# FFN layer-norm statistics, normalisation and token transpose moved one turn later, with the transpose rehoused in the shared ps_x bank

A Trainium2 kernel in raw Bass, reviewed for correctness before it was run.

## The reference

~~~python
import numpy as np
import jax
import jax.numpy as jnp
def _softmax(x, axis=-1):
    return jax.nn.softmax(x, axis=axis)
def _gelu(x):
    return jax.nn.gelu(x, approximate=True)
def _silu(x):
    return jax.nn.silu(x)
def _sigmoid(x):
    return jax.nn.sigmoid(x)
def _layernorm(x, axis=-1, eps=1e-05):
    m = jnp.mean(x, axis=axis, keepdims=True)
    v = jnp.var(x, axis=axis, keepdims=True)
    return (x - m) / jnp.sqrt(v + eps)
def _scatter_add(tgt, idx, src, axis=0):
    return tgt.at[idx].add(src)
def _segment_sum(src, seg, n):
    return jax.ops.segment_sum(src, seg, n)
kernel_name = 'mk_prb_d1_jaxref_r8_866db7'
def setup_inputs(seed: int=0):
    np.random.seed(seed)
    _w = jnp.asarray
    def _L0_attn_setup():
        import jax, jax.numpy as jnp
        import numpy as np
        B, N, DIM, H, DH = (2, 256, 128, 16, 64)
        INNER = H * DH
        EPS = 1e-12
        MAX_LOG_SCALE = np.log(1.0 / 0.01)
        key = jax.random.key(seed)
        k1, k2, k3, k4 = jax.random.split(key, 4)
        x = jax.random.normal(k1, (B, N, DIM), dtype=jnp.float32)
        w_qkv = jax.random.normal(k2, (DIM, 3 * INNER), dtype=jnp.float32) * DIM ** (-0.5)
        w_out = jax.random.normal(k3, (INNER, DIM), dtype=jnp.float32) * INNER ** (-0.5)
        b_out = jax.random.normal(k4, (DIM,), dtype=jnp.float32) * 0.01
        logit_scale = jnp.full((H, 1, 1), jnp.log(10.0), dtype=jnp.float32)
        return {'x': x, 'w_qkv': w_qkv, 'w_out': w_out, 'b_out': b_out, 'logit_scale': logit_scale}
    _L0_attn_in = _L0_attn_setup()
    def _L0_ffn_setup():
        import jax, jax.numpy as jnp
        import numpy as np
        DIM = 128
        DEPTH = 6
        HEADS = 16
        DIM_HEAD = 64
        WINDOW = 32
        INNER = HEADS * DIM_HEAD
        DIM_INNER = int(DIM * 4 * 2 / 3)
        QK_SCALE = 8.0
        def shift_tokens(t):
            a, s = jnp.split(t, 2, -1)
            s = jnp.pad(s, ((0, 0), (1, 0), (0, 0)))[:, :-1]
            return jnp.concatenate([a, s], -1)
        def l2norm(t):
            return t / jnp.maximum(jnp.linalg.norm(t, axis=-1, keepdims=True), 1e-12)
        def rotate_half(x):
            x1, x2 = jnp.split(x, 2, -1)
            return jnp.concatenate([-x2, x1], -1)
        def rotary_tables(n):
            half = jnp.arange(0, DIM_HEAD, 2, dtype=jnp.float32)
            inv_freq = 1.0 / 10000.0 ** (half / DIM_HEAD)
            t = jnp.arange(n, dtype=jnp.float32)
            freqs = t[:, None] * inv_freq[None, :]
            freqs = jnp.concatenate([freqs, freqs], -1)
            base_scale = (half + 0.4 * DIM_HEAD) / (1.4 * DIM_HEAD)
            power = (t - n // 2) / (WINDOW // 2)
            scale = base_scale[None, :] ** power[:, None]
            scale = jnp.concatenate([scale, scale], -1)
            return (freqs, scale)
        def local_attention(q, k, v):
            b, h, n, d = q.shape
            w = WINDOW
            nw = n // w
            bq = q.reshape(b, h, nw, w, d)
            bk = k.reshape(b, h, nw, w, d)
            bv = v.reshape(b, h, nw, w, d)
            def look(t):
                p = jnp.pad(t, ((0, 0), (0, 0), (1, 0), (0, 0), (0, 0)))
                return jnp.concatenate([p[:, :, :nw], p[:, :, 1:]], axis=3)
            bk2, bv2 = (look(bk), look(bv))
            seq = jnp.arange(n).reshape(nw, w)
            seq_p = jnp.pad(seq, ((1, 0), (0, 0)), constant_values=-1)
            jt = jnp.concatenate([seq_p[:nw], seq_p[1:]], axis=1)
            it = seq[:, :, None]
            jb = jt[:, None, :]
            mask = (it < jb) | (it > jb + w) | (jb == -1)
            sim = jnp.einsum('bhwie,bhwje->bhwij', bq, bk2) * QK_SCALE
            sim = jnp.where(mask, -jnp.finfo(sim.dtype).max, sim)
            attn = jax.nn.softmax(sim, -1)
            out = jnp.einsum('bhwij,bhwje->bhwie', attn, bv2)
            return out.reshape(b, h, n, d)
        def attn_layer(x, Wqkv, qs, ksc, Wo):
            b, n, _ = x.shape
            qkv = x @ Wqkv
            q, k, v = jnp.split(qkv, 3, -1)
            sh = lambda t: t.reshape(b, n, HEADS, DIM_HEAD).transpose(0, 2, 1, 3)
            q, k, v = (sh(q), sh(k), sh(v))
            q = l2norm(q) * qs
            k = l2norm(k) * ksc
            freqs, scale = rotary_tables(n)
            cos, sin = (jnp.cos(freqs), jnp.sin(freqs))
            q = q * cos * scale + rotate_half(q) * sin * scale
            inv = 1.0 / scale
            k = k * cos * inv + rotate_half(k) * sin * inv
            out = local_attention(q, k, v)
            out = out.transpose(0, 2, 1, 3).reshape(b, n, INNER)
            return out @ Wo
        def ffn_layer(x, g, bln, W1, b1, W2, b2):
            mu = x.mean(-1, keepdims=True)
            var = ((x - mu) ** 2).mean(-1, keepdims=True)
            xn = (x - mu) / jnp.sqrt(var + 1e-05) * g + bln
            hg = xn @ W1 + b1
            a, gate = jnp.split(hg, 2, -1)
            return a * jax.nn.gelu(gate, approximate=False) @ W2 + b2
        key = jax.random.key(seed)
        ks = jax.random.split(key, 8)
        B, N = (2, 256)
        init = lambda k, shape: jax.random.normal(k, shape, jnp.float32) * 0.02
        return {'x': jax.random.normal(ks[0], (B, N, DIM), jnp.float32), 'Wqkv': init(ks[1], (DEPTH, DIM, 3 * INNER)), 'q_scale': jnp.ones((DEPTH, DIM_HEAD), jnp.float32), 'k_scale': jnp.ones((DEPTH, DIM_HEAD), jnp.float32), 'Wo': init(ks[2], (DEPTH, INNER, DIM)), 'ln_g': jnp.ones((DEPTH, DIM), jnp.float32), 'ln_b': jnp.zeros((DEPTH, DIM), jnp.float32), 'W1': init(ks[3], (DEPTH, DIM, 2 * DIM_INNER)), 'b1': jnp.zeros((DEPTH, 2 * DIM_INNER), jnp.float32), 'W2': init(ks[4], (DEPTH, DIM_INNER, DIM)), 'b2': jnp.zeros((DEPTH, DIM), jnp.float32)}
    _L0_ffn_in = _L0_ffn_setup()
    _d = {'L0_attn_x': _L0_attn_in['x'], 'L0_attn_w_qkv': _L0_attn_in['w_qkv'], 'L0_attn_w_out': _L0_attn_in['w_out'], 'L0_attn_b_out': _L0_attn_in['b_out'], 'L0_attn_logit_scale': _L0_attn_in['logit_scale'], 'L0_ffn_Wqkv': _L0_ffn_in['Wqkv'], 'L0_ffn_q_scale': _L0_ffn_in['q_scale'], 'L0_ffn_k_scale': _L0_ffn_in['k_scale'], 'L0_ffn_Wo': _L0_ffn_in['Wo'], 'L0_ffn_ln_g': _L0_ffn_in['ln_g'], 'L0_ffn_ln_b': _L0_ffn_in['ln_b'], 'L0_ffn_W1': _L0_ffn_in['W1'], 'L0_ffn_b1': _L0_ffn_in['b1'], 'L0_ffn_W2': _L0_ffn_in['W2'], 'L0_ffn_b2': _L0_ffn_in['b2']}
    _x0 = _d['L0_attn_x']
    _d['L0_attn_x'] = jax.random.normal(jax.random.fold_in(jax.random.key(seed), 1), (8, 512, 128), dtype=_x0.dtype)
    del _x0
    return _d
def reference(L0_attn_x, L0_attn_w_qkv, L0_attn_w_out, L0_attn_b_out, L0_attn_logit_scale, L0_ffn_Wqkv, L0_ffn_q_scale, L0_ffn_k_scale, L0_ffn_Wo, L0_ffn_ln_g, L0_ffn_ln_b, L0_ffn_W1, L0_ffn_b1, L0_ffn_W2, L0_ffn_b2):
    def _L0_attn_ref(x, w_qkv, w_out, b_out, logit_scale):
        import jax, jax.numpy as jnp
        import numpy as np
        B, N, DIM, H, DH = (2, 256, 128, 16, 64)
        INNER = H * DH
        EPS = 1e-12
        MAX_LOG_SCALE = np.log(1.0 / 0.01)
        b, n, dim = x.shape
        h = logit_scale.shape[0]
        qkv = x @ w_qkv
        q, k, v = jnp.split(qkv, 3, axis=-1)
        split_heads = lambda t: t.reshape(b, n, h, -1).transpose(0, 2, 1, 3)
        q, k, v = (split_heads(q), split_heads(k), split_heads(v))
        qn = q / jnp.maximum(jnp.linalg.norm(q, axis=-1, keepdims=True), EPS)
        kn = k / jnp.maximum(jnp.linalg.norm(k, axis=-1, keepdims=True), EPS)
        scale = jnp.exp(jnp.minimum(logit_scale, MAX_LOG_SCALE))
        cos_dots = jnp.einsum('bhid,bhjd->bhij', qn, kn) * scale
        attn = jax.nn.softmax(cos_dots, axis=-1)
        out = jnp.einsum('bhij,bhjd->bhid', attn, v)
        out = out.transpose(0, 2, 1, 3).reshape(b, n, -1)
        return out @ w_out + b_out
    def _L0_ffn_ref(x, Wqkv, q_scale, k_scale, Wo, ln_g, ln_b, W1, b1, W2, b2):
        import jax, jax.numpy as jnp
        import numpy as np
        DIM = 128
        DEPTH = 6
        HEADS = 16
        DIM_HEAD = 64
        WINDOW = 32
        INNER = HEADS * DIM_HEAD
        DIM_INNER = int(DIM * 4 * 2 / 3)
        QK_SCALE = 8.0
        def shift_tokens(t):
            a, s = jnp.split(t, 2, -1)
            s = jnp.pad(s, ((0, 0), (1, 0), (0, 0)))[:, :-1]
            return jnp.concatenate([a, s], -1)
        def l2norm(t):
            return t / jnp.maximum(jnp.linalg.norm(t, axis=-1, keepdims=True), 1e-12)
        def rotate_half(x):
            x1, x2 = jnp.split(x, 2, -1)
            return jnp.concatenate([-x2, x1], -1)
        def rotary_tables(n):
            half = jnp.arange(0, DIM_HEAD, 2, dtype=jnp.float32)
            inv_freq = 1.0 / 10000.0 ** (half / DIM_HEAD)
            t = jnp.arange(n, dtype=jnp.float32)
            freqs = t[:, None] * inv_freq[None, :]
            freqs = jnp.concatenate([freqs, freqs], -1)
            base_scale = (half + 0.4 * DIM_HEAD) / (1.4 * DIM_HEAD)
            power = (t - n // 2) / (WINDOW // 2)
            scale = base_scale[None, :] ** power[:, None]
            scale = jnp.concatenate([scale, scale], -1)
            return (freqs, scale)
        def local_attention(q, k, v):
            b, h, n, d = q.shape
            w = WINDOW
            nw = n // w
            bq = q.reshape(b, h, nw, w, d)
            bk = k.reshape(b, h, nw, w, d)
            bv = v.reshape(b, h, nw, w, d)
            def look(t):
                p = jnp.pad(t, ((0, 0), (0, 0), (1, 0), (0, 0), (0, 0)))
                return jnp.concatenate([p[:, :, :nw], p[:, :, 1:]], axis=3)
            bk2, bv2 = (look(bk), look(bv))
            seq = jnp.arange(n).reshape(nw, w)
            seq_p = jnp.pad(seq, ((1, 0), (0, 0)), constant_values=-1)
            jt = jnp.concatenate([seq_p[:nw], seq_p[1:]], axis=1)
            it = seq[:, :, None]
            jb = jt[:, None, :]
            mask = (it < jb) | (it > jb + w) | (jb == -1)
            sim = jnp.einsum('bhwie,bhwje->bhwij', bq, bk2) * QK_SCALE
            sim = jnp.where(mask, -jnp.finfo(sim.dtype).max, sim)
            attn = jax.nn.softmax(sim, -1)
            out = jnp.einsum('bhwij,bhwje->bhwie', attn, bv2)
            return out.reshape(b, h, n, d)
        def attn_layer(x, Wqkv, qs, ksc, Wo):
            b, n, _ = x.shape
            qkv = x @ Wqkv
            q, k, v = jnp.split(qkv, 3, -1)
            sh = lambda t: t.reshape(b, n, HEADS, DIM_HEAD).transpose(0, 2, 1, 3)
            q, k, v = (sh(q), sh(k), sh(v))
            q = l2norm(q) * qs
            k = l2norm(k) * ksc
            freqs, scale = rotary_tables(n)
            cos, sin = (jnp.cos(freqs), jnp.sin(freqs))
            q = q * cos * scale + rotate_half(q) * sin * scale
            inv = 1.0 / scale
            k = k * cos * inv + rotate_half(k) * sin * inv
            out = local_attention(q, k, v)
            out = out.transpose(0, 2, 1, 3).reshape(b, n, INNER)
            return out @ Wo
        def ffn_layer(x, g, bln, W1, b1, W2, b2):
            mu = x.mean(-1, keepdims=True)
            var = ((x - mu) ** 2).mean(-1, keepdims=True)
            xn = (x - mu) / jnp.sqrt(var + 1e-05) * g + bln
            hg = xn @ W1 + b1
            a, gate = jnp.split(hg, 2, -1)
            return a * jax.nn.gelu(gate, approximate=False) @ W2 + b2
        for i in range(DEPTH):
            x = attn_layer(shift_tokens(x), Wqkv[i], q_scale[i], k_scale[i], Wo[i]) + x
            x = ffn_layer(shift_tokens(x), ln_g[i], ln_b[i], W1[i], b1[i], W2[i], b2[i]) + x
        return x
    x = L0_attn_x
    xn = _layernorm(x, axis=-1)
    x = x + _L0_attn_ref(xn, L0_attn_w_qkv, L0_attn_w_out, L0_attn_b_out, L0_attn_logit_scale) + _L0_ffn_ref(xn, L0_ffn_Wqkv, L0_ffn_q_scale, L0_ffn_k_scale, L0_ffn_Wo, L0_ffn_ln_g, L0_ffn_ln_b, L0_ffn_W1, L0_ffn_b1, L0_ffn_W2, L0_ffn_b2)
    return x
_drawn_inputs = setup_inputs
def setup_inputs(seed=0):
    import zlib
    import numpy as np
    out = dict(_drawn_inputs(seed))
    spreads = {'L0_attn_logit_scale': (2.3025851249694824, 0.6),
     'L0_ffn_q_scale': (1.0, 0.6),
     'L0_ffn_k_scale': (1.0, 0.6),
     'L0_ffn_ln_g': (1.0, 0.6),
     'L0_ffn_ln_b': (0.0, 0.8),
     'L0_ffn_b1': (0.0, 0.8),
     'L0_ffn_b2': (0.0, 0.1)}
    factors = {'L0_attn_b_out': 33.835, 'L0_ffn_W1': 3.659, 'L0_ffn_W2': 3.594}
    for name, (base, spread) in spreads.items():
        noise = np.random.default_rng([zlib.crc32(name.encode()), seed]).standard_normal(out[name].shape)
        drawn = base * np.exp(spread * noise) if base else spread * noise
        out[name] = jnp.asarray(drawn.astype(out[name].dtype))
    for name, factor in factors.items():
        out[name] = (out[name] * factor).astype(out[name].dtype)
    return out
~~~

## The kernel before

This version passed the check below.

Parts that the change does not touch are left out, as marked.

~~~python
from contextlib import ExitStack
import numpy as np
import concourse.bass as bass
from concourse import mybir
P = 128
ALU = mybir.AluOpType
ACT = mybir.ActivationFunctionType
F32 = mybir.dt.float32
I32 = mybir.dt.int32
BF16 = mybir.dt.bfloat16
X = mybir.AxisListType.X
DIM = 128
H, DH = 16, 64
PAIRS = H // 2
INNER = H * DH
WIN = 32
KEYS = 2 * WIN
CST = 3 * 128 + KEYS
SEQ = 512
NU = SEQ // P
NW = P // WIN
QK_SCALE = 8.0
MAX_LOG_SCALE = float(np.log(1.0 / 0.01))
NORM_FLOOR = 1e-24
EPS = 1e-5
FH = int(DIM * 4 * 2 / 3)
CH = [P, P, FH - 2 * P]
NC = len(CH)
ONES_ROW = 96
NEG = -1e30
ROOT_CONSTS = (3.0, 12.0, 768.0)
ROOT_SCALE = 8192.0
RS = 11
RS_POOL = 12
STEPS = PAIRS * NU
NB_ = 8
FOLD = {(0, 3): 0, (1, 0): 1, (1, 2): 2, (1, 3): 3}
class Turn:
    def __init__(self, l, b, c, v, first=False, last=False):
        self.l, self.b, self.c, self.v, self.first, self.last = l, b, c, v, first, last
        self.static = isinstance(b, int)
        self.t = l * (NB_ * NU) + b * NU + c
        self.f1, self.f2 = l * NB_ + b - 1, l * NB_ + b - 2
        self.ahead = v if not self.static or b < NB_ - 1 else 1 - v
    def has(self, k):
# ... lines 46 to 48 left out
        return (not self.first or n >= 0) and (not self.last or n < NB_ * NU)
    def ffn(self, d):
        if not self.static:
            return True
# ... lines 53 to 61 left out
def build(nc, x_in, consts, a_logit, a_bout, a_wqk, a_wv, a_wo, l_wqk, l_wv, l_wo, l_scale, l_w1, l_w2, l_small, out, xd, accd, vd):
    NB = x_in.shape[0]
    L = l_w1.shape[0]
    NBLK = NB * NU
# ... lines 66 to 68 left out
    with ExitStack() as ctx:
        def sb(name, shape, dt=F32):
            return ctx.enter_context(nc.sbuf_tensor(name, shape, dt))
        credits = {}
        def sem(name, credit=0):
            s = ctx.enter_context(nc.semaphore(name))
# ... lines 75 to 134 left out
        fh = sb("fh", [P, NC, SEQ])
        ident = cst[:, 0:P]
        t1 = t12[:, 0:2 * INNER]
        t2 = t12[:, 2 * INNER:4 * INNER]
# ... lines 139 to 154 left out
        xnn = pn[:, 0:SEQ]
        fnt = xnT[:]
        fg = qk[:, 0:SEQ]
        fxn = qk[:, 3 * SEQ:4 * SEQ]
        ps = ctx.enter_context(nc.psum_tensor("ps", [P, 8 * 512], F32))
        def bank(n, w=1):
            return ps[:, 512 * n:512 * (n + w)]
        pool0, pool1, pool2, pool3 = bank(0, 2), bank(2, 2), bank(4, 2), bank(6, 2)
        ps_x = bank(1)
        ps_q, ps_k, ps_v, ps_w = bank(4), bank(5), bank(6), bank(7)
        ps_heads = bank(4, 4).rearrange("p (g c) -> p g c", g=NW)
        ps_o = ps[:, 0:DIM]
        s_ld = sem("s_ld")
# ... lines 168 to 233 left out
        l_xt = sem("l_xt")
        l_xT = sem("l_xT")
        l_pq = sem("l_pq")
        l_pk = sem("l_pk")
# ... lines 238 to 246 left out
        l_tk = sem("l_tk")
        l_qT = sem("l_qT")
        l_kT = sem("l_kT")
        l_s = sem("l_s")
# ... lines 251 to 273 left out
        f_xn = sem("f_xn")
        f_xt = sem("f_xt")
        f_T = sem("f_T")
        f_u = sem("f_u")
        f_g = sem("f_g")
        f_h = sem("f_h")
        f_o = sem("f_o")
        f_x = sem("f_x")
        s_fin = sem("s_fin")
        s_out = sem("s_out")
        def keys(odd, u):
            rows = slice(odd * DH, (odd + 1) * DH)
            return (kpad[rows].rearrange("p (a s) c -> p a s c", s=2)[:, :, odd, WIN + u * P:WIN + (u + 1) * P],
                    pool2[rows].rearrange("p (h c) -> p h c", h=PAIRS))
        def layers(eng, turn):
# ... lines 289 to 332 left out
        def _(sp):
# ... lines 334 to 408 left out
            def turn(s):
# ... lines 410 to 412 left out
                if s.has(4):
                    past(sp, l_y, t + 1)
                    rows = xd[bass.ds(s.batch(1), 1)].rearrange("a n d -> (a n) d")
                    sp.dma_start(xs[:, c], rows[WIN + c * P:WIN + (c + 1) * P]).then_inc(l_xs[c], 16)
                if c == 2 and s.ffn(2) and not s.finishes():
                    sp.wait_ge(s_xd, 32 * (2 * NB + s.f2 + 1))
                if s.has(3):
# ... lines 420 to 438 left out
                if s.turn_of(NB - 1, 0) and not s.last:
                    sp.wait_ge(f_bs, s.l + 1)
                    layer_up(s.l + 1)
                if c == 1 and s.ffn(2):
                    if s.finishes():
                        b = s.batch(-2)
# ... lines 445 to 460 left out
        def _(pool):
# ... lines 462 to 510 left out
                    if a == 3 and not last:
                        token_root(b + 1)
                    if a == 4 and not last:
                        normalize_tokens(b + 1)
                    if a == 5 and not last:
                        copy_batch(b + 1)
            token_root(0)
            pool.wait_ge(s_ld, 16 * 3)
            normalize_tokens(0)
            copy_batch(0)
            all_batches(pool, attend)
            pool.wait_ge(a_acc, NB * PAIRS)
            nc.gpsimd.memset(kpad[:], 0.0).then_inc(s_zero, 1)
            def turn(s):
                c, t = s.c, s.t
                if s.has(1):
                    pool.wait_ge(l_rd, t + 2)
                    past(pool, l_pT, t + 1)
                    nc.gpsimd.tensor_tensor(heads(pn[:], H), heads(es[:], H),
                                            rden[:].unsqueeze(2).to_broadcast([P, H, KEYS]), ALU.mult).then_inc(l_p, 1)
                if s.has(3):
                    pool.wait_ge(l_rq, t + 4)
                    nc.gpsimd.tensor_tensor(t1[:, 0:INNER], t1[:, 0:INNER], t2[:, 0:INNER], ALU.add).then_inc(l_rotq, 1)
                    pool.wait_ge(l_rk, t + 4)
                    nc.gpsimd.tensor_tensor(t1[:, INNER:2 * INNER], t1[:, INNER:2 * INNER], t2[:, INNER:2 * INNER],
                                            ALU.add).then_inc(l_rotk, 1)
                    pool.wait_ge(l_gs, t + 4)
                    newton(pool, l_rs, t + 3, rn[:], ss[:], rt[:], scaled=True)
                if c == 0 and s.ffn(1):
                    n = s.f1
                    pool.wait_ge(f_gs, n + 1)
                    newton(pool, f_rs, n, frn[:], fhalf[:], frt[:])
                    past(pool, f_xt, n)
                    nc.gpsimd.tensor_tensor(heads(fnt, NU), xsh[:], agg[:, :, 0:1].to_broadcast([P, NU, DIM]),
                                            ALU.subtract).then_inc(f_dv, 1)
                    pool.wait_ge(f_dv, n + 1)
                    pool.wait_ge(f_rs, (n + 1) * RS_POOL)
                    nc.gpsimd.tensor_tensor(heads(fnt, NU), heads(fnt, NU), frn[:].unsqueeze(2).to_broadcast([P, NU, DIM]),
                                            ALU.mult).then_inc(f_xn, 1)
            layers(pool, turn)
        @block.scalar
        def _(act):
            act.wait_ge(s_ld, 16 * 3)
            act.activation(mask[:], cst[:, P:P + KEYS].unsqueeze(1).to_broadcast([P, H // 2, KEYS]),
                           ACT.Copy).then_inc(s_mask, 1)
            act.activation(msel[:].rearrange("p a q -> p (a q)"), cst[:, P + KEYS:CST], ACT.Copy).then_inc(s_mask, 1)
            act.wait_ge(s_sc, 1)
            act.activation(sc[:], sc[:], ACT.Exp).then_inc(s_sc, 1)
            act.wait_ge(s_sc, 2)
            act.activation(sc[:], sc[:], ACT.Copy, scale=-1.0).then_inc(s_sc, 1)
            def copy_tokens(b):
                act.wait_ge(a_xt, b + 1)
                act.activation(xnT[:], ps_w, ACT.Copy).then_inc(a_xtsb, 1)
            def exponentials(a, n, j):
                t = n * NU + j
                act.wait_ge(a_mx, t + 1)
                past(act, a_T, t - 3)
                for h in range(2):
                    e = act.activation(eA[:, j, h], bank(j % 2 * 2 + h), ACT.Exp, bias=amx[:, j, h:h + 1], scale=-1.0,
                                       accum_out=aden[:, a % 2, j, h:h + 1])
                e.then_inc(a_e, 1)
            def attend(b, first, last):
                for a, i, has in periods(b, first, last):
                    if has(-1):
                        exponentials(a - 1, i - 1, 3)
                    if has(2):
                        n = i + 2
                        past(act, a_tk, n - 1)
                        for half, src in enumerate((ps_q, ps_k)):
                            act.wait_ge(a_p, n * 2 + half + 1)
                            act.activation(qkA[:, a % 2, 2 * half:2 * half + 2].rearrange("p u c -> p (u c)"), src,
                                           ACT.Copy).then_inc(a_qk, 1)
                    if has(0):
                        exponentials(a, i, 0)
                    if has(2):
                        n = i + 2
                        act.wait_ge(a_v, n + 1)
                        past(act, a_vd[a % 2], (b * (PAIRS // 2) + a // 2 + 1) * 16)
                        act.activation(vA[:, a % 2].rearrange("p k d -> p (k d)"), ps_v, ACT.Copy).then_inc(a_vsb, 1)
                    if a == 5 and not last:
                        copy_tokens(b + 1)
                    if has(1):
                        act.wait_ge(a_tq, i + 2)
                        act.activation(qTA[:, (a + 1) % 2], ps_q, ACT.Copy).then_inc(a_qT, 1)
                        act.wait_ge(a_tk, i + 2)
                        act.activation(kTA[:, (a + 1) % 2], ps_k, ACT.Copy).then_inc(a_kT, 1)
                    if last and a == PAIRS:
                        for q in range(NU):
                            act.wait_ge(s_m, q + 1)
                            act.activation(mhL[0][:, q * 4:(q + 1) * 4].rearrange("p h d -> p (h d)"), bank(q),
                                           ACT.Copy).then_inc(s_msb, 1)
                    if has(-1):
                        n = i - 1
                        act.wait_ge(a_rb, n + 1)
                        past(act, a_ysb, n)
                        act.activation(rB, ps_v, ACT.Copy).then_inc(a_rB, 1)
                    if has(0):
                        exponentials(a, i, 1)
# ... lines 609 to 611 left out
            def copy_y(half, src):
                return act.activation(y[:].rearrange("p h (w q) -> p w h q", w=NW)[:, 2 * half:2 * half + 2],
                                      src.rearrange("p (w h q) -> p w h q", w=2, h=H), ACT.Copy)
            def gelu(n, c, layer):
                if c == 0:
                    act.wait_ge(f_bs, layer)
                act.wait_ge(f_u, n * NC + (c + 1))
                past(act, f_h, n * NC + c)
                act.activation(fg[0:CH[c], :], bank(7)[0:CH[c], :], ACT.Gelu,
                               bias=b1s[0:CH[c], NC + c:NC + c + 1]).then_inc(f_g, 1)
            def turn(s):
                c, t = s.c, s.t
                if s.has(3):
                    act.wait_ge(l_pq, t + 4)
                    past(act, l_ss, t + 3)
                    act.activation(sq[:, 0:INNER], pool3, ACT.Square).then_inc(l_sqq, 1)
                if s.has(2):
                    act.wait_ge(l_tq, t + 3)
                    past(act, l_s, t + 2)
                    act.activation(qT[:].rearrange("p h c -> p (h c)"), pool0, ACT.Copy).then_inc(l_qT, 1)
                if s.has(3):
                    act.wait_ge(l_pk, t + 4)
                    act.activation(sq[:, INNER:2 * INNER], pool1, ACT.Square).then_inc(l_sqk, 1)
                if s.has(2):
                    if s.turn_of(-1, 2):
                        act.wait_ge(s_zero, 2)
                    act.wait_ge(l_tk, t + 3)
                    act.activation(*keys(0, (c + 2) % NU), ACT.Copy)
                    act.activation(*keys(1, (c + 2) % NU), ACT.Copy).then_inc(l_kT, 1)
                part = fold_part(s)
                if part is not None:
                    n, v, q = part
                    act.wait_ge(s_m, n * NU + q + 1)
                    act.activation(mhL[v][:, q * 4:(q + 1) * 4].rearrange("p h d -> p (h d)"), ps_x, ACT.Copy).then_inc(s_msb, 1)
                if c == 0 and s.ffn(2):
                    gelu(s.f2, 2, None)
                if c == 1 and s.ffn(1):
                    act.wait_ge(f_xt, s.f1 + 1)
                    act.activation(fxn, bank(6), ACT.Copy).then_inc(f_T, 1)
                if c >= 2 and s.ffn(1):
                    gelu(s.f1, c - 2, s.l + (0 if s.first_batch() else 1))
                if s.has(4):
                    act.wait_ge(l_xt, t + 5)
                    past(act, l_pk, t + 3)
                    act.activation(xT[:, c % 2], ps_x[:, 0:P], ACT.Copy).then_inc(l_xT, 1)
                if s.has(2) and (s.ffn(2) if c == 0 else c >= 2 and s.ffn(1)):
                    act.activation(edge[:], zero[0:1, 0:1], ACT.Exp)
                if s.has(1):
                    act.wait_ge(l_y, t + 2)
                    past(act, l_o, t + 1)
                    copy_y(0, pool2).then_inc(l_y0sb, 1)
                    copy_y(1, pool0).then_inc(l_y1sb, 1)
                if s.has(2):
                    act.wait_ge(l_sub, t + 3)
                    act.activation(es[:], es[:], ACT.Exp, scale=QK_SCALE).then_inc(l_e, 1)
            layers(act, turn)
        @block.vector
        def _(dve):
            def token_statistics(b, blocks):
                for u in blocks:
                    stat = nc.vector.bn_stats(st[:, u], acc[:, bass.ds(b * SEQ + u * P, P)])
                stat.then_inc(a_st, 1)
            def token_moments(b):
                dve.wait_ge(a_st, (b + 1) * 2)
                past(dve, a_dev, b)
                nc.vector.memset(gap[:], 0.0)
                for u in range(NU):
# ... lines 679 to 687 left out
            def smallest(n, j):
                dve.wait_ge(a_s, n * NU + j + 1)
                nc.vector.tensor_reduce(amx[:, j], bank(j % 2 * 2, 2).rearrange("p (s k) -> p s k", s=2), X,
                                        ALU.min).then_inc(a_mx, 1)
            def transpose_weights(a, n, j):
# ... lines 693 to 794 left out
            def gate(n, c):
                dve.wait_ge(f_g, n * NC + (c + 1))
                if c == 0:
                    past(dve, f_o, n)
                nc.vector.scalar_tensor_tensor(out=fh[0:CH[c], c], in0=bank(6)[0:CH[c], :], scalar=b1s[0:CH[c], c:c + 1],
                                               in1=fg[0:CH[c], :], op0=ALU.add, op1=ALU.mult).then_inc(f_h, 1)
            def ffn_bias(l):
                dve.wait_ge(s_w1, (l + 1) * 32)
# ... lines 803 to 805 left out
                for half in range(2):
                    c0 = half * NC
                    nc.vector.tensor_tensor(b1s[:, c0:c0 + NC - 1], sm[:, 2 + c0:1 + c0 + NC], ps_x[:, c0:c0 + NC - 1], ALU.add)
                    last = nc.vector.tensor_tensor(b1s[0:CH[-1], c0 + NC - 1:c0 + NC], sm[0:CH[-1], 1 + c0 + NC:2 + c0 + NC],
                                                   ps_x[0:CH[-1], c0 + NC - 1:c0 + NC], ALU.add)
                last.then_inc(f_bs, 1)
                dve.wait_ge(f_bs, l + 1)
            def turn(s):
                c, t = s.c, s.t
                if s.has(1):
                    dve.wait_ge(l_e, t + 2)
                    nc.vector.tensor_reduce(den[:], heads(es[:], H), X, ALU.add).then_inc(l_den, 1)
                    dve.wait_ge(l_den, t + 2)
                    nc.vector.reciprocal(rden[:], den[:]).then_inc(l_rd, 1)
                if s.turn_of(NB - 1, 1) and not s.last:
                    scale_tables(s.l + 1)
                if s.has(3):
                    u = (c + 3) % NU
                    dve.wait_ge(l_sqq, t + 4)
                    past(dve, l_qn, t + 3)
                    rotate(0, u, pool3, l_rq)
                    dve.wait_ge(l_sqk, t + 4)
                    rotate(1, u, pool1, l_rk)
                    nc.vector.tensor_reduce(ss[:], heads(sq[:], 2 * H), X, ALU.add).then_inc(l_ss, 1)
                    dve.wait_ge(l_ss, t + 4)
                    nc.vector.tensor_tensor(ss[:], ss[:], floor_const[:], ALU.max).then_inc(l_fl, 1)
                    dve.wait_ge(l_fl, t + 4)
                    nc.vector.tensor_scalar(rn[:].bitcast(I32), ss[:].bitcast(I32), -0.5, float(0x5F3759DF),
                                            ALU.mult, ALU.add).then_inc(l_gs, 1)
                if c == 0 and s.ffn(1):
                    statistics(s.f1)
                if s.has(0):
                    dve.wait_ge(l_o, t + 1)
                    xb = x[:, bass.ds((s.b * NU + c) * DIM, DIM)]
                    nc.vector.tensor_tensor(xb, xb, ps_o, ALU.add).then_inc(l_x, 1)
                if s.has(1):
                    dve.wait_ge(l_p, t + 2)
                    past(dve, l_y, t + 1)
                    nc.vector.transpose(pT[:].rearrange("p n h q -> p n h q"),
                                        pn[:].rearrange("p (h n k) -> p n h k", h=H, n=2)).then_inc(l_pT, 1)
                if c == 0 and s.ffn(2):
                    gate(s.f2, 2)
                if c == 1 and s.ffn(2):
                    n = s.f2
                    dve.wait_ge(f_o, n + 1)
                    xb = x[:, bass.ds(s.batch(-2) * SEQ, SEQ)]
                    nc.vector.tensor_tensor(xb, xb, bank(7), ALU.add).then_inc(f_x, 1)
                    if s.finishes():
                        dve.wait_ge(f_x, n + 1)
                        dve.wait_ge(s_accr, 16)
                        nc.vector.tensor_tensor(xb, xb, wm[:, bass.ds(s.batch(-2) * SEQ, SEQ)], ALU.add).then_inc(s_fin, 1)
                if s.turn_of(1, 1):
                    ffn_bias(s.l)
                if c >= 2 and s.ffn(1):
                    gate(s.f1, c - 2)
                if s.has(2):
                    dve.wait_ge(l_s, t + 3)
                    nc.vector.tensor_reduce(mx[:], heads(pool1, H), X, ALU.max).then_inc(l_mx, 1)
# ... lines 864 to 877 left out
            layers(dve, turn)
        @block.tensor
        def _(pe):
            def products(q, a, b, to_bank):
                for h in range(H):
                    to = slot(h)
                    if to // 4 == q:
                        rows = slice(h % 2 * DH, (h % 2 + 1) * DH)
                        m = nc.tensor.matmul(to_bank[:, to % 4 * DIM:(to % 4 + 1) * DIM], a[rows, h // 2], b[rows, h // 2],
                                             start=True, stop=True)
                m.then_inc(s_m, 1)
            def fold(n, q):
                pe.wait_ge(s_wvo, n * 32)
                products(q, wv, wo, ps_x)
            def fold_first(q):
                pe.wait_ge(s_wv0, 32)
                pe.wait_ge(a_e, NB * STEPS - (q < 2))
                products(q, wv0.rearrange("p (h d) -> p h d", h=PAIRS), wo0.rearrange("p (h d) -> p h d", h=PAIRS), bank(q))
            def project(src, i, v, pool):
                for s in range(2):
                    m = nc.tensor.matmul(pool[:, s * 512:(s + 1) * 512], src,
                                         wqkL[v][:, i * INNER + s * 512:i * INNER + (s + 1) * 512], start=True, stop=True)
                return m
            def transposes(i, pool, src):
                for a in range(PAIRS):
                    t = nc.tensor.transpose(pool[:, a * P:(a + 1) * P], src[:, i * INNER + a * P:i * INNER + (a + 1) * P], ident)
                return t
            pe.wait_ge(s_ld, 16 * 3)
            pe.wait_ge(s_wa, 48)
            def transpose_tokens(b):
                pe.wait_ge(a_xn, b + 1)
                for u in range(NU):
                    t = nc.tensor.transpose(ps_w[:, u * P:(u + 1) * P], xnn[:, u * P:(u + 1) * P], ident)
                t.then_inc(a_xt, 1)
            def scores(a, i, j):
# ... lines 913 to 917 left out
                for h in range(2):
                    rows = slice(h * DH, (h + 1) * DH)
                    m = nc.tensor.matmul(bank(j % 2 * 2 + h), qTA[rows, a % 2, j * P:(j + 1) * P], kTA[rows, a % 2],
                                         start=True, stop=True)
                m.then_inc(a_s, 1)
            def values_times(v, part):
                for k in range(part * 8, part * 8 + 8):
                    for h in range(2):
                        cols = slice(h * DH, (h + 1) * DH)
                        for g in range(NW):
                            rows = slice(g * WIN, (g + 1) * WIN)
                            m = nc.tensor.matmul(ps_heads[cols, g, 0:P], vrep[v][rows, k, cols], pTA[rows, v, h, k],
                                                 start=(k == 0), stop=(k == SEQ // WIN - 1), skip_group_check=True)
                return m
            def has(n0, d):
                return n0 is None or 0 <= n0 + d < NB * PAIRS
            def project_pair(m2, e, c, n0=None):
# ... lines 935 to 937 left out
                if has(n0, 2):
# ... lines 939 to 945 left out
                    for u in range(NU):
                        m = nc.tensor.matmul((ps_q, ps_k)[u // 2][:, u % 2 * 256:(u % 2 + 1) * 256], xnT[:, u * P:(u + 1) * P],
                                             wqkL[0][:, bass.ds(c * 256, 256)], start=True, stop=True)
                        if u % 2 == 1:
# ... lines 950 to 952 left out
                    for u in range(NU):
                        m = nc.tensor.matmul(ps_v[:, u * P:(u + 1) * P], xnT[:, u * P:(u + 1) * P],
                                             wvA[:, bass.ds(c * DIM, DIM)], start=True, stop=True)
                    m.then_inc(a_v, 1)
                if has(n0, 0):
                    scores(e, i, 1)
            def attend_pair(m2, e, c, n0=None):
                i = m2 * 2 + e
                if has(n0, 1):
                    n = i + 1
                    pe.wait_ge(a_kn, n + 1)
                    for part, src, done in ((0, ps_q, a_tq), (1, ps_k, a_tk)):
# ... lines 965 to 968 left out
                        for u in range(NU):
                            m = nc.tensor.transpose(src[:, u * P:(u + 1) * P], qkA[:, 1 - e, u, part * P:(part + 1) * P], ident)
                        m.then_inc(done, 1)
                if n0 == NB * PAIRS:
                    for q in range(NU):
                        fold_first(q)
                if has(n0, -1):
# ... lines 976 to 980 left out
                    for j in range(NU):
                        m = nc.tensor.transpose(ps_v[:, j * P:(j + 1) * P], rdenA[:, j * P:(j + 1) * P], ident)
                    m.then_inc(a_rb, 1)
                if has(n0, -2):
# ... lines 985 to 987 left out
                    for u in range(NU):
                        m = nc.tensor.matmul(ps_w[:, u * P:(u + 1) * P], oTA[:, e, u * P:(u + 1) * P],
                                             woA[:, bass.ds(c * DIM, DIM)], start=True, stop=True)
                    m.then_inc(a_o, 1)
# ... lines 992 to 1008 left out
                for n in range(-2, first + 1):
                    project_pair(n // 2, n % 2, (n + 2) % PAIRS, n)
                    if n < first:
                        attend_pair(n // 2, n % 2, (n - first) % PAIRS, n)
                with pe.Fori(0, NB - 1) as b:
                    transpose_tokens(b + 1)
                    with pe.Fori(0, PAIRS // 2) as k:
                        m2 = b * (PAIRS // 2) + k + 2
                        attend_pair(m2, 1, k * 2)
                        project_pair(m2 + 1, 0, k * 2)
                        attend_pair(m2 + 1, 0, k * 2 + 1)
                        project_pair(m2 + 1, 1, k * 2 + 1)
                for n in range(last, NB * PAIRS + 2):
                    attend_pair(n // 2, n % 2, (n - first) % PAIRS, n)
                    if n < NB * PAIRS + 1:
                        project_pair((n + 1) // 2, (n + 1) % 2, (n + 3) % PAIRS, n + 1)
            transpose_tokens(0)
            attend_all()
            def windows_times(u, pools):
                for new in range(2):
                    for w in range(NW):
                        rows = slice(w * WIN, (w + 1) * WIN)
                        m = nc.tensor.matmul(pools[w // 2][:, w % 2 * 512:(w % 2 + 1) * 512], (xs if new else xw)[rows, u],
                                             pT[rows, new].rearrange("p h q -> p (h q)"), start=(new == 0), stop=(new == 1),
                                             skip_group_check=True)
                return m
            def ffn_transpose(n):
                pe.wait_ge(f_xn, n + 1)
                past(pe, f_h, n * NC)
                for k in range(NU):
                    t = nc.tensor.transpose(bank(6)[:, k * P:(k + 1) * P], fnt[:, k * P:(k + 1) * P], ident)
                t.then_inc(f_xt, 1)
            def ffn_up(n, c):
                pe.wait_ge(f_T, n + 1)
                past(pe, f_x, n)
                past(pe, f_h, n * NC + c)
                for half in range(2):
                    m = nc.tensor.matmul(bank(6 + half)[0:CH[c], :],
                                         w1s[:, half * FH + c * P:half * FH + c * P + CH[c]], fxn, start=True, stop=True)
                m.then_inc(f_u, 1)
            def ffn_down(n):
                pe.wait_ge(f_h, (n + 1) * NC)
                for k in range(NU):
                    for c in range(NC):
                        rows = P if c < NC - 1 else ONES_ROW + 1
                        m = nc.tensor.matmul(bank(7)[:, k * DIM:(k + 1) * DIM], fh[0:rows, c, k * P:(k + 1) * P],
                                             w2[0:rows, c], start=(c == 0), stop=(c == NC - 1))
                m.then_inc(f_o, 1)
            def ffn_bias(l):
                pe.wait_ge(s_w1, (l + 1) * 32)
                for half in range(2):
                    for c in range(NC):
                        col = half * NC + c
                        m = nc.tensor.matmul(ps_x[0:CH[c], col:col + 1],
                                             w1[:, half * FH + c * P:half * FH + c * P + CH[c]], sm[:, 1:2], start=True, stop=True)
                m.then_inc(f_b, 1)
            def turn(s):
                c, t = s.c, s.t
                part = fold_part(s)
                if s.has(2):
                    pe.wait_ge(l_qn, t + 3)
                    past(pe, l_y1sb, t + 1)
                    if s.has(3):
                        past(pe, l_xT, t + 4)
                    transposes(0, pool0, qn[:]).then_inc(l_tq, 1)
                    past(pe, l_y0sb, t + 1)
                    transposes(1, pool2, qn[:]).then_inc(l_tk, 1)
                if s.has(0):
                    pe.wait_ge(l_y0sb, t + 1)
                    pe.wait_ge(l_y1sb, t + 1)
                    if s.has(2):
                        pe.wait_ge(l_qT, t + 3)
                    if s.turn_of(0, 0):
                        pe.wait_ge(s_msb, (s.l + 1) * NU)
                    for odd in range(2):
                        for h in range(odd, H, 2):
                            m = nc.tensor.matmul(ps_o, y[:, h], mhL[s.v][:, slot(h)], start=(h == 0), stop=(h == H - 1))
                    m.then_inc(l_o, 1)
                if part is not None:
                    n, v, q = part
                    if s.has(2):
                        pe.wait_ge(l_qT, t + 3)
                    past(pe, l_xT, t + 4)
                    fold(n, q)
                if s.turn_of(1, 1):
                    pe.wait_ge(l_qT, t + 3)
                    ffn_bias(s.l)
                if s.has(3):
                    pe.wait_ge(l_rq, t + 4)
                    pe.wait_ge(l_sqq, t + 4)
                if c == 0 and s.ffn(2):
                    ffn_up(s.f2, 2)
                if c == 1 and s.ffn(1):
                    ffn_transpose(s.f1)
                if c == 1 and s.ffn(2):
                    if not (s.static and s.b in (0, 1)):
                        pe.wait_ge(s_w2, (s.l + 1) * 16)
                    ffn_down(s.f2)
                if c >= 2 and s.ffn(1):
                    if s.turn_of(1, 2):
                        pe.wait_ge(f_w, s.l + 1)
                    ffn_up(s.f1, c - 2)
                if s.has(4):
                    pe.wait_ge(l_xs[c], (s.l * NB + s.b + 2) * 16)
                    if s.has(2):
                        pe.wait_ge(l_qT, t + 3)
                    past(pe, l_xT, t + 4)
                    if part is not None:
                        n, v, q = part
                        pe.wait_ge(s_msb, n * NU + q + 1)
                    if s.turn_of(1, 1):
                        pe.wait_ge(f_bs, s.l + 1)
                    nc.tensor.transpose(ps_x[:, 0:P], xs[:, c], ident).then_inc(l_xt, 1)
                if s.has(2):
                    u = (c + 2) % NU
                    if s.has(3):
                        pe.wait_ge(l_rk, t + 4)
                        pe.wait_ge(l_sqk, t + 4)
                    else:
                        past(pe, l_sub, t + 2)
                    pe.wait_ge(l_qT, t + 3)
                    pe.wait_ge(l_kT, t + 3)
                    for i in range(2):
                        half = slice(i * KEYS, (i + 1) * KEYS)
                        nc.tensor.matmul(pool1[:, i * 512:(i + 1) * 512], msel[half, 0 if u == 0 else 1],
                                         mask[half].rearrange("p h k -> p (h k)"), start=True, stop=False, skip_group_check=True)
                    for a in range(PAIRS):
                        for w in range(NW):
                            key0 = u * P + w * WIN
                            m = nc.tensor.matmul(pool1[w * WIN:(w + 1) * WIN, a * 2 * KEYS:(a + 1) * 2 * KEYS],
                                                 qT[:, a, w * WIN:(w + 1) * WIN], kpad[:, 2 * a:2 * a + 2, key0:key0 + KEYS],
                                                 start=False, stop=True, skip_group_check=True)
                    m.then_inc(l_s, 1)
                if s.has(1):
                    u = (c + 1) % NU
                    pe.wait_ge(l_pT, t + 2)
                    pe.wait_ge(l_xw[u], (s.l * NB + s.b + (2 if c == 3 else 1)) * 16)
                    past(pe, l_x, t + 1)
                    if s.has(2):
                        pe.wait_ge(l_kT, t + 3)
                    else:
                        pe.wait_ge(l_y0sb, t + 1)
                    if s.has(4):
                        pe.wait_ge(l_xT, t + 5)
                    windows_times(u, (pool2, pool0)).then_inc(l_y, 1)
                if s.has(4):
                    if c == 0 and s.ffn(2):
                        pe.wait_ge(f_h, (s.f2 + 1) * NC)
                    if c == 1 and s.ffn(1):
                        pe.wait_ge(f_T, s.f1 + 1)
                    if c == 1 and s.ffn(2):
                        pe.wait_ge(f_x, s.f2 + 1)
                    if c >= 2 and s.ffn(1):
                        pe.wait_ge(f_h, s.f1 * NC + (c - 1))
                    pe.wait_ge(l_xT, t + 5)
                    if s.turn_of(NB - 1, 0):
                        pe.wait_ge(s_wq, (s.l + 2) * 16)
                    if s.turn_of(-1, 0):
                        pe.wait_ge(s_wq, 16)
                        pe.wait_ge(a_acc, NB * PAIRS)
                    project(xT[:, c % 2], 0, s.ahead, pool3).then_inc(l_pq, 1)
                    if s.has(2):
                        pe.wait_ge(l_sub, t + 3)
                    else:
                        past(pe, l_rk, t + 4)
                        past(pe, l_sqk, t + 4)
                    project(xT[:, c % 2], 1, s.ahead, pool1).then_inc(l_pk, 1)
            pe.wait_ge(s_avg, 1)
            pe.wait_ge(s_mask, 2)
            pe.wait_ge(s_row, 2)
            pe.wait_ge(s_msb, NU)
            layers(pe, turn)
def constants():
    row = np.arange(P) % KEYS
    r = (row % WIN)[:, None]
    key = np.arange(KEYS)[None, :]
    first = (row >= WIN)[:, None]
    inside = (r <= key) & (key <= r + WIN) & (~first | (key >= WIN))
# ... lines 1187 to 1208 left out
def kernel(**inputs):
# ... lines 1210 to 1214 left out
    L = wqkv.shape[0]
# ... lines 1216 to 1244 left out
    aps = {k: nc.dram_tensor(f"in_{k}", v.shape, F32, kind="ExternalInput").ap() for k, v in arrays.items()}
    out = nc.dram_tensor("out_0_dram", x_in.shape, F32, kind="ExternalOutput").ap()
    xd = nc.dram_tensor("tokens_dram", [x_in.shape[0], WIN + SEQ + WIN, DIM], F32, kind="Internal").ap()
    accd = nc.dram_tensor("sums_dram", [P, x_in.shape[0] * SEQ], F32, kind="Internal").ap()
    vd = nc.dram_tensor("values_dram", [PAIRS, SEQ, DIM], F32, kind="Internal").ap()
# ... lines 1250 to 1253 left out
~~~

## The change

The feed-forward layer norm for the previous batch moves from the first turn of a batch to the second, so its engines do not stall on freshly shifted tokens. The transpose of the normalised tokens moves from the second turn to the third. It now lands in `ps_x` instead of bank 6, issued between the even and odd heads of the output product. This frees bank 6 from the transpose and drops the waits that held the q projection behind it.

~~~diff
--- before.py
+++ after.py
@@ -535,9 +535,9 @@
                     nc.gpsimd.tensor_tensor(t1[:, INNER:2 * INNER], t1[:, INNER:2 * INNER], t2[:, INNER:2 * INNER],
                                             ALU.add).then_inc(l_rotk, 1)
                     pool.wait_ge(l_gs, t + 4)
                     newton(pool, l_rs, t + 3, rn[:], ss[:], rt[:], scaled=True)
-                if c == 0 and s.ffn(1):
+                if c == 1 and s.ffn(1):
                     n = s.f1
                     pool.wait_ge(f_gs, n + 1)
                     newton(pool, f_rs, n, frn[:], fhalf[:], frt[:])
                     past(pool, f_xt, n)
@@ -637,18 +637,18 @@
                         act.wait_ge(s_zero, 2)
                     act.wait_ge(l_tk, t + 3)
                     act.activation(*keys(0, (c + 2) % NU), ACT.Copy)
                     act.activation(*keys(1, (c + 2) % NU), ACT.Copy).then_inc(l_kT, 1)
+                if c == 2 and s.ffn(1):
+                    act.wait_ge(f_xt, s.f1 + 1)
+                    act.activation(fxn, ps_x, ACT.Copy).then_inc(f_T, 1)
                 part = fold_part(s)
                 if part is not None:
                     n, v, q = part
                     act.wait_ge(s_m, n * NU + q + 1)
                     act.activation(mhL[v][:, q * 4:(q + 1) * 4].rearrange("p h d -> p (h d)"), ps_x, ACT.Copy).then_inc(s_msb, 1)
                 if c == 0 and s.ffn(2):
                     gelu(s.f2, 2, None)
-                if c == 1 and s.ffn(1):
-                    act.wait_ge(f_xt, s.f1 + 1)
-                    act.activation(fxn, bank(6), ACT.Copy).then_inc(f_T, 1)
                 if c >= 2 and s.ffn(1):
                     gelu(s.f1, c - 2, s.l + (0 if s.first_batch() else 1))
                 if s.has(4):
                     act.wait_ge(l_xt, t + 5)
@@ -831,9 +831,9 @@
                     nc.vector.tensor_tensor(ss[:], ss[:], floor_const[:], ALU.max).then_inc(l_fl, 1)
                     dve.wait_ge(l_fl, t + 4)
                     nc.vector.tensor_scalar(rn[:].bitcast(I32), ss[:].bitcast(I32), -0.5, float(0x5F3759DF),
                                             ALU.mult, ALU.add).then_inc(l_gs, 1)
-                if c == 0 and s.ffn(1):
+                if c == 1 and s.ffn(1):
                     statistics(s.f1)
                 if s.has(0):
                     dve.wait_ge(l_o, t + 1)
                     xb = x[:, bass.ds((s.b * NU + c) * DIM, DIM)]
@@ -1033,12 +1033,16 @@
                                              skip_group_check=True)
                 return m
             def ffn_transpose(n):
                 pe.wait_ge(f_xn, n + 1)
-                past(pe, f_h, n * NC)
                 for k in range(NU):
-                    t = nc.tensor.transpose(bank(6)[:, k * P:(k + 1) * P], fnt[:, k * P:(k + 1) * P], ident)
+                    t = nc.tensor.transpose(ps_x[:, k * P:(k + 1) * P], fnt[:, k * P:(k + 1) * P], ident)
                 t.then_inc(f_xt, 1)
+            def tokens_transposed(s):
+                if s.has(2):
+                    pe.wait_ge(l_qT, s.t + 3)
+                past(pe, l_xT, s.t + 4)
+                ffn_transpose(s.f1)
             def ffn_up(n, c):
                 pe.wait_ge(f_T, n + 1)
                 past(pe, f_x, n)
                 past(pe, f_h, n * NC + c)
@@ -1080,13 +1084,19 @@
                         pe.wait_ge(l_qT, t + 3)
                     if s.turn_of(0, 0):
                         pe.wait_ge(s_msb, (s.l + 1) * NU)
                     for odd in range(2):
+                        if odd and c == 2 and s.ffn(1):
+                            tokens_transposed(s)
                         for h in range(odd, H, 2):
                             m = nc.tensor.matmul(ps_o, y[:, h], mhL[s.v][:, slot(h)], start=(h == 0), stop=(h == H - 1))
                     m.then_inc(l_o, 1)
+                elif c == 2 and s.ffn(1):
+                    tokens_transposed(s)
                 if part is not None:
                     n, v, q = part
+                    if c == 2 and s.ffn(1):
+                        pe.wait_ge(f_T, s.f1 + 1)
                     if s.has(2):
                         pe.wait_ge(l_qT, t + 3)
                     past(pe, l_xT, t + 4)
                     fold(n, q)
@@ -1097,10 +1107,8 @@
                     pe.wait_ge(l_rq, t + 4)
                     pe.wait_ge(l_sqq, t + 4)
                 if c == 0 and s.ffn(2):
                     ffn_up(s.f2, 2)
-                if c == 1 and s.ffn(1):
-                    ffn_transpose(s.f1)
                 if c == 1 and s.ffn(2):
                     if not (s.static and s.b in (0, 1)):
                         pe.wait_ge(s_w2, (s.l + 1) * 16)
                     ffn_down(s.f2)
@@ -1117,8 +1125,10 @@
                         n, v, q = part
                         pe.wait_ge(s_msb, n * NU + q + 1)
                     if s.turn_of(1, 1):
                         pe.wait_ge(f_bs, s.l + 1)
+                    if c == 2 and s.ffn(1):
+                        pe.wait_ge(f_T, s.f1 + 1)
                     nc.tensor.transpose(ps_x[:, 0:P], xs[:, c], ident).then_inc(l_xt, 1)
                 if s.has(2):
                     u = (c + 2) % NU
                     if s.has(3):
@@ -1153,10 +1163,8 @@
                     windows_times(u, (pool2, pool0)).then_inc(l_y, 1)
                 if s.has(4):
                     if c == 0 and s.ffn(2):
                         pe.wait_ge(f_h, (s.f2 + 1) * NC)
-                    if c == 1 and s.ffn(1):
-                        pe.wait_ge(f_T, s.f1 + 1)
                     if c == 1 and s.ffn(2):
                         pe.wait_ge(f_x, s.f2 + 1)
                     if c >= 2 and s.ffn(1):
                         pe.wait_ge(f_h, s.f1 * NC + (c - 1))
~~~

## The check

The check is the build for the chip, then a run in the instruction-level simulator with its race detector on. The run must end, and the outputs must be finite and agree with the reference within bounds. The ways it can end:

A. it passes
B. a data race: two accesses to the same memory (SBUF, PSUM or DRAM) that nothing orders, a PSUM bank conflict among them
C. a semaphore race: a wait that different increments can meet, or an increment or clear that is not ordered with a wait and can change what the wait sees
D. deadlock or hang: instructions wait on each other for ever, whether the build finds the cycle, the simulator stops, or the run times out
E. NaN or inf turns up in an output or on the way
F. wrong values: finite, but they differ from the reference by more than the check allows
G. a read of memory that was never written or still holds another tile's data, or an access out of bounds
H. the build refuses the kernel: no space, an operand or instruction that the hardware rules do not allow, or a check of the builder such as low-precision accumulation
I. the chip stops the program with an error

## The review, before the run

**Turn schedule.** With NB = 8, NU = 4 and L = 6, t = 32l + 4b + c. Vector runs `statistics(s.f1)` at c = 1, and Pool normalises at c = 1. PE transposes at c = 2, and Scalar copies to `fxn` at c = 2. In a steady turn the chain runs forward: `f_gs`, `f_xn`, `f_xt`, `f_T`. Nothing Pool or Vector needs at c = 1 comes from PE at c = 2. Scalar issues `l_qT` before its new `f_xt` wait, so PE and Scalar do not wait on each other.

**ps_x (bank 1).**
- Earlier contents are `pool0` transposes, which Scalar reads; `pe.wait_ge(l_qT, s.t + 3)` covers them.
- The previous turn's token transpose is covered by `past(pe, l_xT, s.t + 4)`.
- Fold results are covered by the `s_msb` wait before the previous token transpose.
- `ffn_bias` belongs to turn (1,1) and is closed by `f_bs`.
- Later writers at c = 2 are the fold at (1,2) and the `xs` transpose, both after `f_T`.
- `windows_times` into `pool0` follows `ffn_up(s.f1, 0)`, which also waits on `f_T`.
- Scalar copies `fxn` before the fold copy, matching PE order.

**Open accumulation.** `ps_o` is in bank 0 and the inserted transposes are in bank 1. The Trainium skill, "PSUM — Partial Sum Buffer", says a group's start clears bits only in its own bank and written quadrants. The half-finished head sum therefore survives.

**Banks 6 and 7.** Dropping `past(pe, f_h, n * NC)` from `ffn_transpose` is safe because bank 6 is no longer its target. Projection at c = 0 waits for `f_h`, at c = 1 for `f_x`, and at c ≥ 2 for `f_h`. `ffn_up` keeps its own waits.

**SBUF reuse.** The last reader of `fxn` is `ffn_up(s.f2, 2)` at c = 0, earlier in PE order than the transpose that raises `f_xt`. `fnt` is guarded by `past(pool, f_xt, n)`. The hidden load of `xsh` and the body of `statistics` cannot be read here. Moving producer and consumers together by one turn keeps them inside the same batch.

**Draining turns: least trusted.** `tokens_transposed` runs whenever `c == 2 and s.ffn(1)`, and it calls `past(pe, l_xT, s.t + 4)` with no condition on `has`. The only increment of `l_xT` is Scalar's copy under `s.has(4)`, one per turn. That copy brings the count to t + 5, so the final total is L·32 = 192. The semaphore is declared `sem("l_xT")`, with no credit.

- Last layer, (6,2): t = 186, wait for 190, which turn 185 supplied. This is fine.
- Last layer, (7,2): t = 160 + 28 + 2 = 190, wait for 194. `has(4)` tests 34 < 32 and is false, as are `has(3)` and `has(2)`. The count stopped at 192 after (6,3).
- (8,2), through the new `elif`: t = 194, wait for 198, also out of reach.

`ffn(1)` must hold at (7,2) and (8,2), because batches 6 and 7 of the last layer still need their feed-forward. PE therefore stops between the even and odd heads of (7,2). `f_xt` for n = 46 never comes, so Scalar stops at `act.wait_ge(f_xt, s.f1 + 1)`. `l_o` never rises and Vector stops too.

The existing code shows that this wait needs a guard. Before the `pool0` transposes, the same `past(pe, l_xT, t + 4)` sits under `if s.has(3)`, inside `if s.has(2)`. That condition matters only where the pipeline drains. The other uses sit under `has(4)` or in fold turns with b ≤ 1. The body of `past` is hidden. A clamp at the final count would save the change, but then the old guard would have no purpose.

**Numerics.** Operands and arithmetic are unchanged, and no new unwritten read was found.

Chances: A 6%, B 3%, C 1%, D 87%, E 0.5%, F 1%, G 0.5%, H 0.5%, I 0.5%.

Forecast: D

## The result

The version deadlocked.

~~~text
DeadlockException: Deadlock detected!
simulate(): machine quiescent with 19 timeline(s) still parked — deadlock:
  core 0 I-13487: parked on SemWait { wait: SyncWait { sync_type: semaphore, id: 202, ant_name: Some("l_o"), wait_mode: sem_ge_imm, wait_value: Some(191), wait_reg: None }, receive_overhead_ns: 7 }
  core 0 I-13489: parked on DeviceAcquire { device: Engine { engine: DVE, component: WAIT_STAGE }, role: OTHER, parts: DeviceParts { mask: 65535, mode: 0 } }
  core 0 I-1535: parked on SemWait { wait: SyncWait { sync_type: semaphore, id: 203, ant_name: Some("l_x"), wait_mode: sem_ge_imm, wait_value: Some(192), wait_reg: None }, receive_overhead_ns: 0 }
  core 0 I-23123: parked on SemWait { wait: SyncWait { sync_type: semaphore, id: 176, ant_name: Some("l_xT"), wait_mode: sem_ge_imm, wait_value: Some(194), wait_reg: None }, receive_overhead_ns: 12 }
  core 0 I-6597: parked on SemWait { wait: SyncWait { sync_type: semaphore, id: 212, ant_name: Some("f_gs"), wait_mode: sem_ge_imm, wait_value: Some(48), wait_reg: None }, receive_overhead_ns: 35 }
  core 0 I-6599: parked on DeviceAcquire { device: Engine { engine: Pool, component: WAIT_STAGE }, role: OTHER, parts: DeviceParts { mask: 65535, mode: 0 } }
  core 0 I-6601: parked on DeviceAcquire { device: Engine { engine: Pool, component: WAIT_STAGE }, role: OTHER, parts: DeviceParts { mask: 65535, mode: 0 } }
  core 0 I-6603: parked on DeviceAcquire { device: Engine { engine: Pool, component: WAIT_STAGE }, role: OTHER, parts: DeviceParts { mask: 65535, mode: 0 } }
  core 0 I-6605: parked on DeviceAcquire { device: Engine { engine: Pool, component: WAIT_STAGE }, role: OTHER, parts: DeviceParts { mask: 65535, mode: 0 } }
  core 0 I-6607: parked on DeviceAcquire { device: Engine { engine: Pool, component: WAIT_STAGE }, role: OTHER, parts: DeviceParts { mask: 65535, mode: 0 } }
  core 0 I-6609: parked on DeviceAcquire { device: Engine { engine: Pool, component: WAIT_STAGE }, role: OTHER, parts: DeviceParts { mask: 65535, mode: 0 } }
  core 0 I-6611: parked on DeviceAcquire { device: Engine { engine: Pool, component: WAIT_STAGE }, role: OTHER, parts: DeviceParts { mask: 65535, mode: 0 } }
  core 0 I-6613: parked on DeviceAcquire { device: Engine { engine: Pool, component: WAIT_STAGE }, role: OTHER, parts: DeviceParts { mask: 65535, mode: 0 } }
  core 0 I-6621: parked on DeviceAcquire { device: Engine { engine: Pool, component: ISSUE_QUEUE }, role: OTHER, parts: DeviceParts { mask: 65535, mode: 0 } }
  core 0 I-9503: parked on SemWait { wa
~~~

## The repair

A later version passed the same check. Against the failing version:

~~~diff
--- before.py
+++ after.py
@@ -1034,19 +1034,19 @@
                 return m
             def ffn_transpose(n):
                 pe.wait_ge(f_xn, n + 1)
                 for k in range(NU):
                     t = nc.tensor.transpose(ps_x[:, k * P:(k + 1) * P], fnt[:, k * P:(k + 1) * P], ident)
                 t.then_inc(f_xt, 1)
             def tokens_transposed(s):
                 if s.has(2):
                     pe.wait_ge(l_qT, s.t + 3)
-                past(pe, l_xT, s.t + 4)
+                pe.wait_ge(l_xT, s.t + 4 if s.has(4) else L * NBLK)
                 ffn_transpose(s.f1)
             def ffn_up(n, c):
                 pe.wait_ge(f_T, n + 1)
                 past(pe, f_x, n)
                 past(pe, f_h, n * NC + c)
                 for half in range(2):
                     m = nc.tensor.matmul(bank(6 + half)[0:CH[c], :],
                                          w1s[:, half * FH + c * P:half * FH + c * P + CH[c]], fxn, start=True, stop=True)
                 m.then_inc(f_u, 1)
~~~

## Why

**The lines.** The new `tokens_transposed(s)` contains `past(pe, l_xT, s.t + 4)` with no condition on the turn. It is called in every turn with `c == 2 and s.ffn(1)`, including the turns of the last layer in which the pipeline drains.

**What feeds the count.** The only increment of `l_xT` printed is the Scalar copy `act.activation(xT[:, c % 2], ps_x[:, 0:P], ACT.Copy).then_inc(l_xT, 1)`, under `if s.has(4)`. It brings the count to t + 5 in its turn. With t = 32l + 4b + c, the last such turn is layer 5, batch 6, c = 3. There t = 187 and 4·6 + 3 + 4 = 31, which is below 32. The count ends at 192, the value that the repair writes as `L * NBLK`.

**Where it stops.** In the turn (layer 5, batch 7, c = 2), t = 160 + 28 + 2 = 190, so the wait asks for 194. The message shows this wait: `l_xT` with `wait_value: Some(194)`. `past` therefore does not clamp its value here. No increment of `l_xT` remains to come, so this is not a cycle. It is a wait for a count that is never produced.

**Code order and the others.**
- PE: in that turn PE issues the even heads into `ps_o`. It then meets the `l_xT` wait inside `tokens_transposed`. The odd heads and `m.then_inc(l_o, 1)` come after it.
- Vector: in the same turn `dve.wait_ge(l_o, t + 1)` asks for 191, the value shown for `l_o`. Vector waits for PE, whose increment stands behind the stuck wait.
- Pool: it has run on to batch 8, c = 1, where n = 40 + 8 - 1 = 47. Its `pool.wait_ge(f_gs, n + 1)` asks for 48, as shown. The `statistics(s.f1)` call for that trip lies later in Vector's code than its `l_o` wait.
- Scalar: by the code it should stop at `act.wait_ge(f_xt, s.f1 + 1)`, because the transposes that raise `f_xt` follow the `l_xT` wait on PE. The printed message breaks off before it confirms this.

The wait on `l_x` for 192 lies on an instruction whose engine the printed text does not name.

**The repair.** One line changes: `pe.wait_ge(l_xT, s.t + 4 if s.has(4) else L * NBLK)`. Turns with `has(4)` keep the old value. At batch 7, c = 2 the wait becomes 192, and so does the one at batch 8, c = 2, which would otherwise have asked for 198. The value 192 says that Scalar has copied the last `xs` transpose out of `ps_x`, which is one of the orderings needed before the bank is overwritten.

This is a cure and silences nothing. PE has even observed the count already: in turn 187 it passes `pe.wait_ge(l_xT, t + 5)`, which is 192, before the projection. By the same reasoning the wait repeats one from the previous turn's projection, so guarding it with `if s.has(4)`, or dropping it, should also serve (not run).

**What has nothing to do with it.** The rest of the change stays as it was in the passing version: the statistics and normalisation at c = 1, the transpose in `ps_x` between the head halves, the new `f_T` waits, and the removed `past(pe, f_h, n * NC)` and projection wait.

**Not settled.** The bodies of `past` and `ffn` are partly hidden. That `ffn(1)` holds in batch 7 follows from the parked wait itself. That it holds in batch 8 follows from Pool's wait for 48.

## On a chip

Yes, it would hang on a chip too: TensorE would wait for a count of 194 on a semaphore that receives 192 increments, whatever the timing. This rests on the count in the code and on the Trainium skill, "Debugging Trainium Hangs", which names an unsatisfiable semaphore wait as a cause of kernel hangs and an execution timeout as what follows. It was not run on a chip.

## The review in hindsight

The review named the line, the turn and the value. The deciding step was to follow the wait beyond the steady state into the draining turns: "The count stopped at 192 after (6,3)" against a wait for 194 at t = 190. It backed this with the older code, where the same `past(pe, l_xT, t + 4)` stands under `if s.has(3)`. The tool's values of 194 for `l_xT` and 191 for `l_o` agree with its account.

One gap did not touch the forecast. Under `ps_x` it says "Earlier contents are `pool0` transposes, which Scalar reads", and closes that with the `l_qT` wait. In the two draining turns that reach `tokens_transposed` with `has(4)` false, batches 7 and 8 at c = 2, `has(2)` is false too, and besides the `xs` transpose an earlier tenant of bank 1 is the `w = 3` part of `windows_times`. At batch 7, c = 2 that is released by `pe.wait_ge(l_y1sb, t + 1)` before the head products. For batch 8, c = 2 the same wait in turn 191 covers it. The place is safe, but the review did not show it.

It also left open whether `past` clamps its value. The parked wait for 194 answers that it does not.

## What to carry to other kernels

When a semaphore wait is moved or added in a software pipeline, compare its value with the final total of the increments in the draining turns, where the producer's condition has become false while the consumer's still holds. Here the producer ran under `has(4)` and the new consumer under `ffn(1)`, and the two conditions end at different turns. If the same wait stands under a guard elsewhere in the code, find out which turns that guard excludes before using it bare.
